# A change to a kernel

A Trainium2 kernel in raw Bass. Each change is traced through the code before it is run; then its result is given, and at the end why.

## The inputs

From the reference program:

~~~python
kernel_name = 'mk_conv_preact_d2_conv_nchw64_r2_24f79a'
~~~

The reference program's inputs, by name, type and shape:

~~~text
x: float32 [32, 32, 56, 56]
L0_conv_w: float32 [32, 32, 3, 3]
L0_conv_gamma: float32 [32]
L0_conv_beta: float32 [32]
L0_conv_bn_mean: float32 [32]
L0_conv_bn_var: float32 [32]
L1_conv_wp_a: float32 [18, 32, 3, 3]
L1_conv_bp_a: float32 [18]
L1_conv_wc_a: float32 [32, 32, 3, 3]
L1_conv_w1_a: float32 [32, 32, 1, 1]
L1_conv_b1_a: float32 [32]
L1_conv_wp_p: float32 [18, 32, 3, 3]
L1_conv_bp_p: float32 [18]
L1_conv_wc_p: float32 [32, 32, 3, 3]
L1_conv_w1_p: float32 [32, 32, 1, 1]
L1_conv_b1_p: float32 [32]
L1_conv_w0: float32 [32, 32, 5, 5]
L1_conv_b0: float32 [32]
~~~

## The kernel

This version passes the check below. Parts that the changes do not touch are left out, as marked.

~~~python
import numpy as np
import concourse.bass as bass
from concourse import mybir
from contextlib import ExitStack
F32 = mybir.dt.float32
BF16 = mybir.dt.bfloat16
U32 = mybir.dt.uint32
ALU = mybir.AluOpType
ACT = mybir.ActivationFunctionType
AX = mybir.AxisListType
B, C, H, W = 32, 32, 56, 56
KW = W // 2 + 1
IMG = H * W
TAPS = 9
NB = 2
QB = 4
NQ = B // QB
PB = 2
PH = PB * H
ZP = 60
SPX = H * KW
QPX = QB * SPX
T = -(-QPX // 128)
NK = NB * T
SLOTS = 6
NU = NK // SLOTS
HALF = SLOTS // 2
OFF = 2 * TAPS
PT = OFF + C
PTP = 64
ROW = KW * C
TX, TY = H + 1, KW + 1
CELLS = TX * TY
CELL = 4 * C
CG = 4
NG = C // CG
RB = 7
RFILLS = H // RB
RPX = RB * W
CFILLS = RFILLS // 2
EPS_GN = 1e-5
EPS_SPEC = 1e-8
LEVELS = 15.0
MAGIC = float(2 ** 23)
PI = float(np.pi)
TWO_PI_HI = 6.28125
TWO_PI_LO = float(2 * np.pi - 6.28125)
PI_BELOW = 3.1415925
KWG = -(-KW // 4)
O_COLS = [0, 7, 14, 22, KW]
OFILLS = len(O_COLS) - 1
WCOLS = W + 1
W_CUTS = [round(i * WCOLS / 16) for i in range(17)]
FAR = -1e30
OWN = {0: [("index1", 0)]}
BACK = {0: [("back0", 0)], 1: [("back0", 1)], 2: [("back0", 2)], 3: [("back0", 3), ("back1", 0)],
        4: [("back1", 1)], 5: [("back1", 2)], 6: [("back1", 3)]}
FRONT = {7: [("l0", 0), ("l0", 1)], 8: [("fft0", 0)], 9: [("fft0", 1)], 10: [("fft0", 2)], 11: [("fft0", 3)],
         12: [("fft1", 0)], 13: [("fft1", 1)], 14: [("fft1", 2)], 15: [("fft1", 3), ("index0", 0)]}
PROLOGUE = [("l0", 0), ("l0", 1), ("fft0", 0), ("fft0", 1), ("fft0", 2), ("fft0", 3),
            ("fft1", 0), ("fft1", 1), ("fft1", 2), ("index0", 0), ("start", 0), ("fft1", 3)]
EPILOGUE = [("back0", 0), ("back0", 1), ("back0", 2), ("back0", 3),
            ("back1", 0), ("back1", 1), ("back1", 2), ("back1", 3)]
FILLS = {("l0", 0): RFILLS, ("fft", 0): 8 + 4, ("fft", 2): KWG + 2 * OFILLS, ("fft", 3): KWG + 2 * OFILLS,
         ("back", 1): NG // 2 + NG // 2 + 16, ("back", 2): CFILLS}
def fills(name, step):
    return FILLS.get((name.rstrip("01") if name != "l0" else name, step), 0)
def gap_steps(gap, has_back, has_front):
    out = []
    for table, ahead, used in ((OWN, 0, True), (BACK, -1, has_back), (FRONT, 1, has_front)):
        if used:
            out += [(name, ahead, step) for name, step in table.get(gap, [])]
    return out
def iteration_fills(has_back, has_front):
    return sum(fills(n, s) for g in range(NU) for n, _, s in gap_steps(g, has_back, has_front))
PROLOGUE_FILLS = sum(fills(n, s) for n, s in PROLOGUE)
DVE_L0, DVE_FFT, DVE_IDX, DVE_BACK = 21, 13, 11, 10
ACT_BACK = 2
def build(nc, a):
    x_rows = a["x"].rearrange("b c h w -> (b c) (h w)")
    out_rows = a["out"].rearrange("b c h w -> (b c) (h w)")
    x1_d = nc.dram_tensor("x1_d", (B * C, IMG), F32, kind="Internal").ap()
    xg_d = nc.dram_tensor("xg_d", (B, C, H, W), F32, kind="Internal").ap()
    table_d = nc.dram_tensor("table_d", (2 * NB * QB * CELLS, CELL), F32, kind="Internal").ap()
    off_d = nc.dram_tensor("off_d", (NB, 128 * T, OFF), F32, kind="Internal").ap()
    point_d = nc.dram_tensor("point_d", (NB, B * H, ROW), F32, kind="Internal").ap()
    def_d = nc.dram_tensor("def_d", (NB, 128 * T * C), F32, kind="Internal").ap()
    table_v = table_d.rearrange("(s x y) k -> s x y k", s=2 * NB * QB, x=TX)
    ctx = ExitStack()
    with ctx:
        def sb(name, shape, dt=F32):
            return ctx.enter_context(nc.sbuf_tensor(name, shape, dt))
        def sem(name):
            return ctx.enter_context(nc.semaphore(name))
        f1 = sb("f1", [H, 2 * H])
        f2 = sb("f2", [2 * W, 2, 4 * KW])
        i1 = sb("i1", [PH, 2, 2 * PH])
        i2 = sb("i2", [CG * KW, 2, CG * W])
        ident = sb("ident", [128, 128])
        pos_wh = sb("pos_wh", [3, PTP])
        pos_ww = sb("pos_ww", [2, PTP])
        pos_h = sb("pos_h", [3, PH])
        pos_w = sb("pos_w", [2, KW])
        cell0 = sb("cell0", [128, T])
        cell_sum = sb("cell_sum", [128, T])
        w_off = sb("w_off", [128, NB, 4, PTP])
        b_off = sb("b_off", [2 * PTP, NB])
        w_def = sb("w_def", [3 * C, NB, 3, C])
# ... lines 109 to 111 left out
        sign_w = sb("sign_w", [128, TAPS, 128], BF16)
        bn_scale = sb("bn_scale", [128, 1])
        bn_bias = sb("bn_bias", [128, 1])
        small = sb("small", [128, 16])
        stats = sb("stats", [128, 7, 6])
        ones = sb("ones", [128, 128])
        gath = sb("gath", [128, SLOTS, TAPS * CELL])
# ... lines 119 to 124 left out
        US = 18000
        u = sb("u", [128, US])
        def areas():
            at = [0]
            def take(parts, n):
                at[0] += n
                assert at[0] <= US, at[0]
                return u[0:parts, at[0] - n:at[0]]
            return take
        zeros = gath[:, :, :].rearrange("p s n -> p (s n)")[:, 0:TY * CELL]
# ... lines 135 to 145 left out
        s_map = [take(PH, 32 * C) for _ in range(NB)]
# ... lines 147 to 151 left out
        s_off = [take(PH, KW * OFF).rearrange("p (w o) -> p w o", w=KW) for _ in range(NB)]
# ... lines 153 to 165 left out
        k_x = take(PB * C, IMG)
        ring = [ctx.enter_context(nc.psum_tensor(f"ring{i}", [128, 512], F32)) for i in range(2)]
        ps_xt = [ctx.enter_context(nc.psum_tensor(f"ps_xt{i}", [128, 512], F32)) for i in range(2)]
        ps_def = ctx.enter_context(nc.psum_tensor("ps_def", [128, 512], F32))
        consts_in = sem("consts_in")
        setup_out = sem("setup_out")
        zeros_ready = sem("zeros_ready")
        turn = [sem("pool_turn"), sem("dve_turn")]
        zeroed = sem("zeroed")
        setup_dve = sem("setup_dve")
        setup_act = sem("setup_act")
        setup_sum = sem("setup_sum")
        stage_open = sem("stage_open")
        ring_full = [sem(f"ring_full{i}") for i in range(2)]
        ring_free = [sem(f"ring_free{i}") for i in range(2)]
# ... lines 181 to 195 left out
        map_ready = [sem("amp_ready"), sem("pha_ready")]
# ... lines 197 to 199 left out
        off_out = [sem("off_out0"), sem("off_out1")]
        off_in = sem("off_in")
        index_done = sem("index_done")
        parts_in = sem("parts_in")
# ... lines 204 to 216 left out
        chain_back = sem("chain_back")
        achain_back = sem("achain_back")
        gathered = [sem(f"gathered{i}") for i in range(SLOTS)]
        idx_ready = sem("idx_ready")
        weighted = sem("weighted")
        xo_ready = sem("xo_ready")
        xt_full = sem("xt_full")
# ... lines 224 to 227 left out
        def wait(eng, s, n):
            if not (isinstance(n, int) and n <= 0):
                eng.wait_ge(s, n)
        def chained(eng, s, per, inst):
            n = [0]
            def link(ins=None):
                if ins is None:
                    assert n[0] == per, (s, n[0], per)
                    return
                n[0] += 1
                ins.then_inc(s, 1)
                eng.wait_ge(s, inst * per + n[0])
            return link
        def stage_no(q, name):
            order = ("back0", "back1", "l0", "fft0", "fft1")
            if name not in order:
                return None
            n = order.index(name)
            if isinstance(q, int) and q <= 0:
                return 3 * (q + 1) + n - 2
            if isinstance(q, int) and q == NQ:
                return 5 * NQ - 2 + n
            return q * 5 + 1 + n
        def full(eng, b0, n):
            wait(eng, ring_full[n % 2], b0 + n // 2 + 1)
            return ring[n % 2]
        def free(eng, b0, n):
            wait(eng, ring_free[n % 2], b0 + n // 2)
            return ring[n % 2]
        FX, FK = 0, 8
        FZ, FO, FT = 0, KWG, KWG + OFILLS
        BY, BA, BZ, BO = 0, NG // 2, NG, 0
# ... lines 260 to 273 left out
        def program(eng, mid, stage):
            done = 0
            for name, step in PROLOGUE:
                if name == "start":
                    mid.start()
                else:
                    stage(name, 0, step, stage_no(-1, name), done // 2)
                    done += fills(name, step)
            walk(0, False, True, mid, stage)
            with eng.Fori(1, NQ - 1) as q:
                walk(q, True, True, mid, stage)
            walk(NQ - 1, True, False, mid, stage)
            done += iteration_fills(False, True) + (NQ - 2) * iteration_fills(True, True)
            done += iteration_fills(True, False)
            for name, step in EPILOGUE:
                stage(name, NQ - 1, step, stage_no(NQ, name), done // 2)
                done += fills(name, step)
        block = ctx.enter_context(nc.Block())
        @block.gpsimd
        def _(pool):
            pool.wait_ge(zeroed, NB * QB * 16)
            with pool.Fori(0, NQ) as q:
                with pool.Fori(0, NU) as g:
                    for s in range(SLOTS):
                        pool.wait_ge(idx_ready, q * NK + g * SLOTS + s + 1)
                        pool.sem_inc(turn[0], 1)
                        for n in range(TAPS):
                            pool.indirect_dma_start(
                                gath[:, s, n * CELL:(n + 1) * CELL], None, table_d[:, :],
                                bass.IndirectOffsetOnAxis(idx_slot[:, s, n:n + 1], 0)).then_inc(gathered[s], 16)
        @block.sync
        def _(sp):
            loads = [(f1, "f1"), (f2, "f2"), (i1, "i1"), (i2, "i2"), (ident, "ident"), (pos_wh, "pos_wh"),
                     (pos_ww, "pos_ww"), (pos_h, "pos_h"), (pos_w, "pos_w"), (cell0, "cell0"), (cell_sum, "cell_sum"), (w_off, "w_off"), (b_off, "b_off"), (w_def, "w_def"),
                     (w5, "w5"), (b5, "b5"), (bnp, "bnp")]
            for tile, name in loads:
                sl = tuple(slice(None) for _ in tile.shape)
# ... lines 311 to 323 left out
            def stage(name, f, step, no, b0):
# ... lines 325 to 337 left out
                elif name[:3] == "fft":
# ... lines 339 to 360 left out
                    else:
                        br = step - 2
                        last = FT + OFILLS - 1
                        sp.wait_ge(ring_free[last % 2], b0 + last // 2 + 1)
                        px = pr * PB * SPX
                        sp.dma_start(off_d[br, px:px + PB * SPX, :].rearrange("(p w) o -> p w o", w=KW),
                                     s_off[br]).then_inc(off_out[br], 16)
                        sp.dma_start(point_d[br, bass.ds(first * H, PH), :].rearrange("p (w o) -> p w o", w=KW),
                                     s_pt[br]).then_inc(off_out[br], 16)
                        if step == 3:
                            for i in range(NB):
                                sp.wait_ge(table_out[i], m * 128 + 128)
                                sp.wait_ge(off_out[i], m * 32 + 32)
                            sp.sem_inc(stage_open, 1)
                elif name[:5] == "index":
                    br = int(name[5])
                    i = f * 2 + br
                    sp.wait_ge(table_out[br], f * 256 + 256)
                    sp.wait_ge(off_out[br], f * 64 + 64)
                    wait(sp, index_done, i)
                    sp.dma_start(n_pos, off_d[br].rearrange("(p t) o -> p t o", t=T)).then_inc(off_in, 16)
                    sp.wait_ge(off_in, i * 16 + 16)
                else:
                    pr = int(name[4])
                    m = f * 2 + pr
                    rows = f * 128 + pr * PB * C
                    if step == 0:
                        r0 = f * (QB * H) + pr * PH
                        sp.wait_ge(def_out, f * 32 + 32)
                        sp.dma_start(k_am[:, 0:ROW], point_d[0, bass.ds(r0, PH), :]).then_inc(parts_in, 16)
                        sp.dma_start(k_ph[:, ROW:], point_d[1, bass.ds(r0, PH), :]).then_inc(parts_in, 16)
                        lo = pr * PB * SPX * C
                        for br, dst in ((0, k_am[:, ROW:]), (1, k_ph[:, 0:ROW])):
                            sp.dma_start(dst, def_d[br, lo:lo + PH * ROW].rearrange("(p n) -> p n", p=PH))\
                                .then_inc(parts_in, 16)
                        sp.dma_start(k_x, x1_d[bass.ds(rows, PB * C), :]).then_inc(x1_in, 16)
                    elif step == 3:
                        sp.wait_ge(sum_ready, m + 1)
# ... lines 399 to 401 left out
            def store_deform(q, br):
                sp.wait_ge(def_ready, q * (2 * NU) + (br + 1) * (NU))
                sp.dma_start(def_d[br].rearrange("(p n) -> p n", p=128),
                             deform[:, br * T:(br + 1) * T, :].rearrange("p t c -> p (t c)")).then_inc(def_out, 16)
            def mid(q, g, n):
                if isinstance(g, int) and g == NU - 1:
                    store_deform(q, 0)
                    store_deform(q, 1)
            mid.start = lambda: None
            program(sp, mid, stage)
        @block.tensor
        def _(pe):
            pe.wait_ge(consts_in, 16 * 18)
            pe.wait_ge(setup_dve, 1)
            nc.tensor.matmul(ps_def[:, 0:1], ones[:, :], small[:, 0:1], start=True, stop=True)\
                .then_inc(setup_sum, 1)
# ... lines 418 to 437 left out
            def mid(q, g0, n):
                br = [int(g0 > NU // 2)] * 2 if g0 != NU // 2 else [0, 1]
                if n == 1:
                    chunk_loop(q, g0, lambda h: br[h])
                else:
                    with pe.Fori(g0, g0 + n) as g:
                        chunk_loop(q, g, lambda h: br[h])
            mid.start = lambda: None
            def stage(name, f, step, no, b0):
# ... lines 447 to 460 left out
                elif name[:3] == "fft":
# ... lines 462 to 483 left out
                    if step >= 2:
# ... lines 485 to 494 left out
                        for i in range(OFILLS):
# ... lines 496 to 503 left out
                            for c2, (w0, w1) in enumerate(groups):
                                nc.tensor.matmul(
                                    bank[c2 * PTP:(c2 + 1) * PTP, 0:(w1 - w0) * PH], pos_wh[:, :],
                                    pos_h[:, :].unsqueeze(1).broadcast_to([3, w1 - w0, PH]), start=False, stop=False)
                            for c2, (w0, w1) in enumerate(groups):
                                ins = nc.tensor.matmul(
                                    bank[c2 * PTP:(c2 + 1) * PTP, 0:(w1 - w0) * PH], pos_ww[:, :],
                                    pos_w[:, w0:w1].unsqueeze(2).broadcast_to([2, w1 - w0, PH]),
                                    start=False, stop=True)
                            ins.then_inc(ring_full[(FO + i) % 2], 1)
                        pe.wait_ge(t_ready, m * (NB * OFILLS) + (br + 1) * OFILLS)
# ... lines 515 to 518 left out
                                ins = nc.tensor.transpose(bank[0:PH, n * 2 * PTP:n * 2 * PTP + k],
                                                          s_t[0:k, i, n * PH:(n + 1) * PH], ident[0:k, 0:k])
                            ins.then_inc(ring_full[(FT + i) % 2], 1)
                elif name[:4] == "back":
                    pr = int(name[4])
                    m = f * 2 + pr
                    if step == 1:
# ... lines 526 to 569 left out
        @block.scalar
        def _(act):
            cp = lambda out, in_: nc.scalar.activation(out, in_, ACT.Copy)
            act.wait_ge(consts_in, 16 * 18)
            nc.scalar.activation(sign_w[:, :, :].rearrange("p t o -> p (t o)"), l_x[:, 0:TAPS * 128], ACT.Sign)
            nc.scalar.activation(l_t[:, 1920:1920 + TAPS * 128], l_x[:, 0:TAPS * 128], ACT.Abs).then_inc(setup_act, 1)
            act.wait_ge(setup_dve, 1)
# ... lines 577 to 591 left out
            def mid(q, g0, n):
                if g0 == 0:
                    wait(act, def_out, q * 32)
                if n == 1:
                    chunk_loop(q, g0)
                else:
                    with act.Fori(g0, g0 + n) as g:
                        chunk_loop(q, g)
            mid.start = lambda: None
            def stage(name, f, step, no, b0):
# ... lines 602 to 617 left out
                elif name[:3] == "fft":
# ... lines 619 to 645 left out
                    else:
# ... lines 647 to 651 left out
                               bank[:, 0:n * PH].rearrange("p (m b h) -> p m b h", m=n, b=PB)).then_inc(z_ready, 1)
                            act.wait_ge(z_ready, m * (NB * KWG) + br * KWG + i + 1)
                            act.sem_inc(ring_free[(FZ + i) % 2], 1)
                        for i in range(OFILLS):
                            bank = full(act, b0, FO + i)
                            last_half = (O_COLS[i + 1] - O_COLS[i] - 4) * PH
                            if last_half == 4 * PH:
                                ins = nc.scalar.activation(s_t[:, i, :], bank[:, 0:4 * PH], ACT.Identity,
                                                           bias=b_off[:, br:br + 1])
# ... lines 661 to 673 left out
                                cp(s_off[br][:, lo:hi, :], ps[:, c2, 0:hi - lo, 0:OFF])
                                ins = cp(s_pt[br][:, lo:hi, :], ps[:, c2, 0:hi - lo, OFF:PT])
                            ins.then_inc(ring_free[(FT + i) % 2], 1)
                elif name[:4] == "back":
                    pr = int(name[4])
                    m = f * 2 + pr
                    if step == 0:
# ... lines 681 to 722 left out
        def _(dve):
            v = nc.vector
            dve.wait_ge(setup_act, 1)
            v.memset(zeros, 0.0)
            v.memset(l_t[:, 0:1500 + 420], 0.0).then_inc(zeros_ready, 1)
            v.memset(ones[:, :], 1.0)
            v.tensor_reduce(small[:, 0:1], l_t[:, 1920:1920 + TAPS * 128], AX.X, ALU.add)
            v.tensor_scalar(small[:, 2:3], bnp[:, 3:4], 1e-5, None, ALU.add).then_inc(setup_dve, 1)
            dve.wait_ge(setup_act, 2)
            n = [1]
            def step1(ins):
                n[0] += 1
                ins.then_inc(setup_dve, 1)
                dve.wait_ge(setup_dve, n[0])
# ... lines 737 to 765 left out
            def fill_slot(s, k):
                src = idx_all[:, k, :] if isinstance(k, int) else idx_all[:, bass.ds(k, 1), :].rearrange(
                    "p a n -> p (a n)")
                v.tensor_copy(idx_slot[:, s, :], src).then_inc(idx_ready, 1)
            def mid(q, g0, n):
                if n == 1:
                    last = isinstance(q, int) and q == NQ - 1 and g0 == NU - 1
                    chunk_loop(q, g0, None if last else (lambda g: (g + 1) % NU * SLOTS))
                else:
                    with dve.Fori(g0, g0 + n) as g:
                        chunk_loop(q, g, lambda g: None)
            def start():
                for s in range(SLOTS):
                    fill_slot(s, s)
            mid.start = start
            def rstd(link, n_th, f):
                dve.sem_inc(turn[1], 1)
                link(v.bn_aggr(small[:, 10:12], stats[:, :, :].rearrange("p a b -> p (a b)")))
                link(v.tensor_scalar(small[:, 5:6], small[:, 11:12], EPS_GN, None, ALU.add))
                dve.sem_inc(var_ready, 1)
                dve.wait_ge(std_ready, f * 2 + n_th + 1)
                link(v.reciprocal(small[:, 8:9], small[:, 6:7]))
                link(v.tensor_scalar(small[:, 7:8], small[:, 8:9], small[:, 8:9], small[:, 5:6], ALU.mult, ALU.mult))
                link(v.tensor_scalar(small[:, 7:8], small[:, 7:8], -0.5, 1.5, ALU.mult, ALU.add))
                link(v.tensor_tensor(small[:, 8:9], small[:, 8:9], small[:, 7:8], ALU.mult))
            def stage(name, f, step, no, b0):
# ... lines 792 to 860 left out
                        link(v.tensor_tensor(s_map[1][:, 2 * C:(2 + KW) * C], s_at, s_mx, ALU.mult))
                        link()
                        dve.sem_inc(map_ready[1], 1)
                elif name[:5] == "index":
                    br = int(name[5])
                    i = f * 2 + br
                    link = chained(dve, chain_idx[br], DVE_IDX - br, f)
# ... lines 868 to 870 left out
                    X, Y = slice(0, TAPS), slice(TAPS, OFF)
# ... lines 872 to 888 left out
                else:
                    pr = int(name[4])
                    m = f * 2 + pr
                    if step == 0:
                        link = chained(dve, chain_back, DVE_BACK, m)
                        v.memset(k_a[:, 0:2, :], 0.0)
                        v.memset(k_a[:, 2 + W:, :], 0.0)
                        dve.wait_ge(parts_in, m * 64 + 64)
                        link(v.tensor_scalar(k_k, k_ph, 1 / (2 * PI), 1.5 * MAGIC, ALU.mult, ALU.add))
                        link(v.tensor_scalar(k_k, k_k, 1.5 * MAGIC, None, ALU.subtract))
                        link(v.scalar_tensor_tensor(k_ph, k_k, -TWO_PI_HI, k_ph, ALU.mult, ALU.add))
# ... lines 900 to 921 left out
def constants():
    def trig(n, m):
        k = np.outer(np.arange(n), np.arange(m)) % H
        c, s = np.cos(2 * np.pi * k / H), np.sin(2 * np.pi * k / H)
        c[(k == 14) | (k == 42)] = 0.0
        s[(k == 0) | (k == 28)] = 0.0
        return c, s
# ... lines 929 to 948 left out
    out["ident"] = np.eye(128)
    px = np.arange(128 * T)
    inside = px < QPX
    b, r = np.divmod(px, SPX)
    a3, b3 = np.divmod(np.arange(TAPS), 3)
    si, sj = (a3 == 2) * 1.0, (b3 == 2) * 1.0
    pos_wh, pos_ww = np.zeros((3, PTP)), np.zeros((2, PTP))
    pos_wh[:, 0:TAPS] = np.ones(TAPS), FAR * si, a3 - si
    pos_wh[2, TAPS:OFF] = b3 - sj
    pos_ww[:, TAPS:OFF] = np.ones(TAPS), FAR * sj
    rows, cols = np.tile(np.arange(H), PB), np.arange(KW)
    out["pos_wh"], out["pos_ww"] = pos_wh, pos_ww
    out["pos_h"] = np.stack([rows, rows == 0, np.ones(PH)])
    out["pos_w"] = np.stack([cols, cols == 0])
    out["cell_sum"] = 2 * np.where(inside, b * CELLS, 0).reshape(128, T) + NB * QB * CELLS
    out["cell0"] = np.where(inside, b * CELLS, 0).reshape(128, T) + NB * QB * CELLS
    return {k: np.ascontiguousarray(v, dtype=np.float32) for k, v in out.items()}
def layouts(inputs):
# ... lines 967 to 973 left out
    out["bnp"] = np.stack([np.tile(f["L0_conv_" + n], QB) for n in ("gamma", "beta", "bn_mean", "bn_var")], 1)
    w_off = np.zeros((4, C, NB, 4, PTP), np.float32)
    b_off = np.zeros((2, PTP, NB), np.float32)
    w_def = np.zeros((3, C, NB, 3, C), np.float32)
    for br, s in enumerate("ap"):
        wp, w1, wc = f["L1_conv_wp_" + s], f["L1_conv_w1_" + s], f["L1_conv_wc_" + s]
        for n in range(TAPS):
            a3, b3 = divmod(n, 3)
            for ch in (n, TAPS + n):
                for dh in range(3):
                    for dw in range(3):
                        e, g = dh - 1 - (a3 == 2) + 2, dw - 1 - (b3 == 2) + 2
                        w_off[g, :, br, e, ch] = wp[ch, :, dh, dw]
            w_def[b3, :, br, a3, :] = wc[:, :, (a3 + 1) % 3, (b3 + 1) % 3].T
        w_off[2, :, br, 2, OFF:PT] = w1[:, :, 0, 0].T
        b_off[:, 0:OFF, br] = f["L1_conv_bp_" + s]
        b_off[:, OFF:PT, br] = f["L1_conv_b1_" + s]
    out["w_off"] = w_off.reshape(128, NB, 4, PTP)
    out["b_off"] = b_off.reshape(2 * PTP, NB)
    out["w_def"] = w_def.reshape(3 * C, NB, 3, C)
    w5 = np.zeros((4, C, 5, 2, C), np.float32)
    w0 = f["L1_conv_w0"]
    for g in range(4):
        w5[g, :, :, 0, :] = w0[:, :, :, g].transpose(1, 2, 0)
    w5[3, :, :, 1, :] = w0[:, :, :, 4].transpose(1, 2, 0)
    out["w5"] = w5.reshape(128, 5, 2, C)
    out["b5"] = np.tile(f["L1_conv_b0"], 2 * PB).reshape(2 * PB * C, 1)
    return {k: np.ascontiguousarray(v) for k, v in out.items()}
def kernel(**inputs):
    import concourse.bacc as bacc
    from concourse.bass_utils import run_bass_kernel_spmd
    nc = bacc.Bacc("TRN2", target_bir_lowering=False, num_devices=1)
    arrays = {**layouts(inputs), **constants()}
    aps = {n: nc.dram_tensor("in_" + n, v.shape, mybir.dt.from_np(v.dtype), kind="ExternalInput").ap()
           for n, v in arrays.items()}
    aps["out"] = nc.dram_tensor("out_0", (B, C, H, W), F32, kind="ExternalOutput").ap()
    build(nc, aps)
    r = run_bass_kernel_spmd(nc, [{"in_" + n: v for n, v in arrays.items()}], core_ids=[0])
    return r.results[0]["out_0"]
~~~

## The check

Each version is built for the chip and then run in the instruction-level simulator with its race detector on. The run must end, and the outputs must be finite and agree with the reference within bounds. A version can fail by a data race, a semaphore race, a deadlock, NaN or inf, wrong values, a read of memory that it has not written, or a refusal by the build. The simulator fills memory that was never written with NaN and refuses most reads of bytes that still belong to an earlier tile. The race detector takes semaphore waits and drains, with what follows from them, as order. Queue order serves between TensorE's matmuls and transposes, except in the row-tile case below; on another engine it does not order a compute instruction's write after an earlier compute instruction's read, whatever the distance. It also counts as data races, when nothing orders them, two engines on one PSUM bank and 32-partition quadrant, reads included; two matmuls from different row tiles of one tiling mode into one bank and quadrant; and two Pool instructions in which different Q7 cores both read or both write the same 16 partitions, the cores being counted from each operand's start partition. A wait on an engine's compute instruction covers its earlier compute instructions. Most reads of SBUF or PSUM bytes last written under another tensor's name are refused, padding included.

## Change 1, to the kernel above

~~~diff
--- before.py
+++ after.py
@@ -19,7 +19,13 @@
 PH = PB * H
 ZP = 60
 SPX = H * KW
-QPX = QB * SPX
+SAMPLED, ORDER = 2, (0, 1, 3, 2)
+SB, SBC = 2, 7
+SC = SB * SBC
+SN = SBC * H
+SUNITS = NB * SB * TAPS
+SR = 3
+QPX = (QB - 1) * SPX + H * (KW - SC)
 T = -(-QPX // 128)
 NK = NB * T
 SLOTS = 6
@@ -55,8 +61,10 @@
 OWN = {0: [("index1", 0)]}
 BACK = {0: [("back0", 0)], 1: [("back0", 1)], 2: [("back0", 2)], 3: [("back0", 3), ("back1", 0)],
         4: [("back1", 1)], 5: [("back1", 2)], 6: [("back1", 3)]}
-FRONT = {7: [("l0", 0), ("l0", 1)], 8: [("fft0", 0)], 9: [("fft0", 1)], 10: [("fft0", 2)], 11: [("fft0", 3)],
-         12: [("fft1", 0)], 13: [("fft1", 1)], 14: [("fft1", 2)], 15: [("fft1", 3), ("index0", 0)]}
+FRONT = {6: [("l0", 0), ("l0", 1)], 7: [("fft0", 0)], 8: [("fft0", 1)], 9: [("fft0", 2)], 10: [("fft0", 3)],
+         11: [("fft1", 0)], 12: [("fft1", 1)], 13: [("fft1", 2), ("index0", 0)], 14: [("fft1", 3)]}
+UNITS = (1, 3, 3, 1, 3, 3, 1, 3, 1, 4, 4, 3, 1, 3, 2)
+assert sum(UNITS) == SUNITS and sum(UNITS[:13]) >= SUNITS // 2
 PROLOGUE = [("l0", 0), ("l0", 1), ("fft0", 0), ("fft0", 1), ("fft0", 2), ("fft0", 3),
             ("fft1", 0), ("fft1", 1), ("fft1", 2), ("index0", 0), ("start", 0), ("fft1", 3)]
 EPILOGUE = [("back0", 0), ("back0", 1), ("back0", 2), ("back0", 3),
@@ -64,9 +72,11 @@
 FILLS = {("l0", 0): RFILLS, ("fft", 0): 8 + 4, ("fft", 2): KWG + 2 * OFILLS, ("fft", 3): KWG + 2 * OFILLS,
          ("back", 1): NG // 2 + NG // 2 + 16, ("back", 2): CFILLS}
 def fills(name, step):
+    if name == "samp":
+        return 8 * len(step)
     return FILLS.get((name.rstrip("01") if name != "l0" else name, step), 0)
 def gap_steps(gap, has_back, has_front):
-    out = []
+    out = [("samp", 0, range(sum(UNITS[:gap]), sum(UNITS[:gap + 1])))]
     for table, ahead, used in ((OWN, 0, True), (BACK, -1, has_back), (FRONT, 1, has_front)):
         if used:
             out += [(name, ahead, step) for name, step in table.get(gap, [])]
@@ -85,6 +95,7 @@
     off_d = nc.dram_tensor("off_d", (NB, 128 * T, OFF), F32, kind="Internal").ap()
     point_d = nc.dram_tensor("point_d", (NB, B * H, ROW), F32, kind="Internal").ap()
     def_d = nc.dram_tensor("def_d", (NB, 128 * T * C), F32, kind="Internal").ap()
+    samp_d = nc.dram_tensor("samp_d", (2, NB, H, SC * C), F32, kind="Internal").ap()
     table_v = table_d.rearrange("(s x y) k -> s x y k", s=2 * NB * QB, x=TX)
     ctx = ExitStack()
     with ctx:
@@ -97,10 +108,10 @@
         i1 = sb("i1", [PH, 2, 2 * PH])
         i2 = sb("i2", [CG * KW, 2, CG * W])
         ident = sb("ident", [128, 128])
-        pos_wh = sb("pos_wh", [3, PTP])
-        pos_ww = sb("pos_ww", [2, PTP])
-        pos_h = sb("pos_h", [3, PH])
-        pos_w = sb("pos_w", [2, KW])
+        pos_wh = sb("pos_wh", [128, PTP])
+        pos_ww = sb("pos_ww", [128, PTP])
+        pos_h = sb("pos_h", [128, PH])
+        pos_w = sb("pos_w", [128, KW])
         cell0 = sb("cell0", [128, T])
         cell_sum = sb("cell_sum", [128, T])
         w_off = sb("w_off", [128, NB, 4, PTP])
@@ -112,6 +123,16 @@
         sign_w = sb("sign_w", [128, TAPS, 128], BF16)
         bn_scale = sb("bn_scale", [128, 1])
         bn_bias = sb("bn_bias", [128, 1])
+        w_samp = sb("w_samp", [128, NB, TAPS, C])
+        y_less = sb("y_less", [128, 8])
+        x_less = sb("x_less", [PH, 1])
+        fold = sb("fold", [128, C])
+        samp_x = sb("samp_x", [PH, NB, 32 * C])
+        samp_p = sb("samp_p", [128, NB, SB * SN])
+        tent_x = sb("tent_x", [PH, 2, SN])
+        tent_y = sb("tent_y", [128, SR, 4, SN])
+        samp_t = sb("samp_t", [128, SN])
+        samp_s = sb("samp_s", [H, 2, SBC * C])
         small = sb("small", [128, 16])
         stats = sb("stats", [128, 7, 6])
         ones = sb("ones", [128, 128])
@@ -166,11 +187,13 @@
         k_x = take(PB * C, IMG)
         ring = [ctx.enter_context(nc.psum_tensor(f"ring{i}", [128, 512], F32)) for i in range(2)]
         ps_xt = [ctx.enter_context(nc.psum_tensor(f"ps_xt{i}", [128, 512], F32)) for i in range(2)]
+        ps_x, ps_y, ps_acc = (ctx.enter_context(nc.psum_tensor(n, [128, 512], F32))
+                              for n in ("ps_x", "ps_y", "ps_acc"))
         ps_def = ctx.enter_context(nc.psum_tensor("ps_def", [128, 512], F32))
         consts_in = sem("consts_in")
         setup_out = sem("setup_out")
         zeros_ready = sem("zeros_ready")
-        turn = [sem("pool_turn"), sem("dve_turn")]
+        turn = [sem("pool_turn"), sem("dve_turn"), sem("sp_turn")]
         zeroed = sem("zeroed")
         setup_dve = sem("setup_dve")
         setup_act = sem("setup_act")
@@ -217,6 +240,20 @@
         chain_back = sem("chain_back")
         achain_back = sem("achain_back")
         gathered = [sem(f"gathered{i}") for i in range(SLOTS)]
+        samp_in = sem("samp_in")
+        px_full = sem("px_full")
+        px_used = sem("px_used")
+        py_full = sem("py_full")
+        py_used = sem("py_used")
+        dx_made = sem("dx_made")
+        dy_made = sem("dy_made")
+        tx_ready = sem("tx_ready")
+        ty_ready = sem("ty_ready")
+        ty_used = sem("ty_used")
+        acc_copied = sem("acc_copied")
+        fold_full = sem("fold_full")
+        samp_ready = sem("samp_ready")
+        samp_out = [sem("samp_out0"), sem("samp_out1")]
         idx_ready = sem("idx_ready")
         weighted = sem("weighted")
         xo_ready = sem("xo_ready")
@@ -304,7 +341,8 @@
         @block.sync
         def _(sp):
             loads = [(f1, "f1"), (f2, "f2"), (i1, "i1"), (i2, "i2"), (ident, "ident"), (pos_wh, "pos_wh"),
-                     (pos_ww, "pos_ww"), (pos_h, "pos_h"), (pos_w, "pos_w"), (cell0, "cell0"), (cell_sum, "cell_sum"), (w_off, "w_off"), (b_off, "b_off"), (w_def, "w_def"),
+                     (pos_ww, "pos_ww"), (pos_h, "pos_h"), (pos_w, "pos_w"),
+                     (w_samp, "w_samp"), (y_less, "y_less"), (x_less, "x_less"), (fold, "fold"), (cell0, "cell0"), (cell_sum, "cell_sum"), (w_off, "w_off"), (b_off, "b_off"), (w_def, "w_def"),
                      (w5, "w5"), (b5, "b5"), (bnp, "bnp")]
             for tile, name in loads:
                 sl = tuple(slice(None) for _ in tile.shape)
@@ -362,24 +400,39 @@
                         br = step - 2
                         last = FT + OFILLS - 1
                         sp.wait_ge(ring_free[last % 2], b0 + last // 2 + 1)
-                        px = pr * PB * SPX
-                        sp.dma_start(off_d[br, px:px + PB * SPX, :].rearrange("(p w) o -> p w o", w=KW),
-                                     s_off[br]).then_inc(off_out[br], 16)
+                        def store_off(px, part, w0):
+                            n = H * (KW - w0)
+                            sp.dma_start(off_d[br, px:px + n, :].rearrange("(p w) o -> p w o", w=KW - w0),
+                                         s_off[br][part:part + H, w0:, :]).then_inc(off_out[br], 16)
+                        for b in range(PB):
+                            n = pr * PB + b
+                            store_off(ORDER.index(n) * SPX, b * H, SC if n == SAMPLED else 0)
                         sp.dma_start(point_d[br, bass.ds(first * H, PH), :].rearrange("p (w o) -> p w o", w=KW),
                                      s_pt[br]).then_inc(off_out[br], 16)
                         if step == 3:
                             for i in range(NB):
                                 sp.wait_ge(table_out[i], m * 128 + 128)
-                                sp.wait_ge(off_out[i], m * 32 + 32)
+                                sp.wait_ge(off_out[i], m * 48 + 48)
                             sp.sem_inc(stage_open, 1)
+                elif name == "samp":
+                    for s in step:
+                        if s % TAPS == TAPS - 1:
+                            i = s // TAPS
+                            n = f * (NB * SB) + i
+                            br, batch = i // SB, i % SB
+                            sp.wait_ge(samp_ready, n + 1)
+                            sp.sem_inc(turn[2], 1)
+                            sp.dma_start(samp_d[bass.ds(f % 2, 1), br, :, batch * SBC * C:(batch + 1) * SBC * C]
+                                         .rearrange("a h n -> (a h) n"), samp_s[:, i % 2, :]).then_inc(samp_out[i % 2], 16)
                 elif name[:5] == "index":
                     br = int(name[5])
                     i = f * 2 + br
                     sp.wait_ge(table_out[br], f * 256 + 256)
-                    sp.wait_ge(off_out[br], f * 64 + 64)
+                    sp.wait_ge(off_out[br], f * 96 + 96)
                     wait(sp, index_done, i)
                     sp.dma_start(n_pos, off_d[br].rearrange("(p t) o -> p t o", t=T)).then_inc(off_in, 16)
                     sp.wait_ge(off_in, i * 16 + 16)
+                    sp.sem_inc(turn[2], 1)
                 else:
                     pr = int(name[4])
                     m = f * 2 + pr
@@ -389,10 +442,20 @@
                         sp.wait_ge(def_out, f * 32 + 32)
                         sp.dma_start(k_am[:, 0:ROW], point_d[0, bass.ds(r0, PH), :]).then_inc(parts_in, 16)
                         sp.dma_start(k_ph[:, ROW:], point_d[1, bass.ds(r0, PH), :]).then_inc(parts_in, 16)
-                        lo = pr * PB * SPX * C
+                        for i in range(2):
+                            sp.wait_ge(samp_out[i], f * (NB * SB // 2 * 16) + NB * SB // 2 * 16)
                         for br, dst in ((0, k_am[:, ROW:]), (1, k_ph[:, 0:ROW])):
-                            sp.dma_start(dst, def_d[br, lo:lo + PH * ROW].rearrange("(p n) -> p n", p=PH))\
-                                .then_inc(parts_in, 16)
+                            for b in range(PB):
+                                n = pr * PB + b
+                                w0 = SC if n == SAMPLED else 0
+                                lo, size = ORDER.index(n) * SPX * C, H * (KW - w0) * C
+                                sp.dma_start(dst[b * H:(b + 1) * H, w0 * C:],
+                                             def_d[br, lo:lo + size].rearrange("(p n) -> p n", p=H))\
+                                    .then_inc(parts_in, 16)
+                                if n == SAMPLED:
+                                    sp.dma_start(dst[b * H:(b + 1) * H, 0:SC * C],
+                                                 samp_d[bass.ds(f % 2, 1), br].rearrange("a h n -> (a h) n"))\
+                                        .then_inc(parts_in, 16)
                         sp.dma_start(k_x, x1_d[bass.ds(rows, PB * C), :]).then_inc(x1_in, 16)
                     elif step == 3:
                         sp.wait_ge(sum_ready, m + 1)
@@ -411,7 +474,7 @@
             program(sp, mid, stage)
         @block.tensor
         def _(pe):
-            pe.wait_ge(consts_in, 16 * 18)
+            pe.wait_ge(consts_in, 16 * 22)
             pe.wait_ge(setup_dve, 1)
             nc.tensor.matmul(ps_def[:, 0:1], ones[:, :], small[:, 0:1], start=True, stop=True)\
                 .then_inc(setup_sum, 1)
@@ -504,11 +567,11 @@
                             for c2, (w0, w1) in enumerate(groups):
                                 nc.tensor.matmul(
                                     bank[c2 * PTP:(c2 + 1) * PTP, 0:(w1 - w0) * PH], pos_wh[:, :],
-                                    pos_h[:, :].unsqueeze(1).broadcast_to([3, w1 - w0, PH]), start=False, stop=False)
+                                    pos_h[:, :].unsqueeze(1).broadcast_to([128, w1 - w0, PH]), start=False, stop=False)
                             for c2, (w0, w1) in enumerate(groups):
                                 ins = nc.tensor.matmul(
                                     bank[c2 * PTP:(c2 + 1) * PTP, 0:(w1 - w0) * PH], pos_ww[:, :],
-                                    pos_w[:, w0:w1].unsqueeze(2).broadcast_to([2, w1 - w0, PH]),
+                                    pos_w[:, w0:w1].unsqueeze(2).broadcast_to([128, w1 - w0, PH]),
                                     start=False, stop=True)
                             ins.then_inc(ring_full[(FO + i) % 2], 1)
                         pe.wait_ge(t_ready, m * (NB * OFILLS) + (br + 1) * OFILLS)
@@ -519,6 +582,52 @@
                                 ins = nc.tensor.transpose(bank[0:PH, n * 2 * PTP:n * 2 * PTP + k],
                                                           s_t[0:k, i, n * PH:(n + 1) * PH], ident[0:k, 0:k])
                             ins.then_inc(ring_full[(FT + i) % 2], 1)
+                elif name == "samp":
+                    def positions(s):
+                        u_n = f * SUNITS + s
+                        br, batch, tap = s // (SB * TAPS), s // TAPS % SB, s % TAPS
+                        if s % (SB * TAPS) == 0:
+                            pe.wait_ge(samp_in, f * NB + br + 1)
+                        at = samp_p[:, br, batch * SN:(batch + 1) * SN]
+                        wait(pe, px_used, u_n)
+                        nc.tensor.matmul(ps_x[0:PH, 0:SN], ident[:, tap:tap + 1].broadcast_to([128, PH]), at,
+                                         start=True, stop=True).then_inc(px_full, 1)
+                        wait(pe, py_used, u_n)
+                        nc.tensor.matmul(ps_y[:, 0:SN], ident[:, TAPS + tap:TAPS + tap + 1]
+                                         .broadcast_to([128, 128]), at, start=True, stop=True).then_inc(py_full, 1)
+                    def weighted_sum(s, base, h):
+                        br, tap = s // (SB * TAPS), s % TAPS
+                        if tap == 0 and h == 0:
+                            wait(pe, samp_ready, f * (NB * SB) + s // TAPS)
+                        pe.wait_ge(ring_free[1], base + 2 * h + 2)
+                        for j in range(4):
+                            ins = nc.tensor.matmul(ps_acc[j * C:(j + 1) * C, 0:SN], w_samp[:, br, tap, :],
+                                                   tent_y[:, (2 * s + h) % SR, j, :],
+                                                   start=(tap == 0 and h == 0), stop=(tap == TAPS - 1 and h == 1))
+                        ins.then_inc(ty_used, 1)
+                    for s in step:
+                        base = b0 + (s - step[0]) * 4
+                        br = s // (SB * TAPS)
+                        if s == step[0]:
+                            positions(s)
+                        pe.wait_ge(tx_ready, f * SUNITS + (s + 1))
+                        for g in range(8):
+                            bank = free(pe, base, g)
+                            nc.tensor.matmul(bank[:, 0:SN], samp_x[:, br, g * 128:(g + 1) * 128],
+                                             tent_x[:, s % 2, :], start=True, stop=True)\
+                                .then_inc(ring_full[g % 2], 1)
+                            if g == 5:
+                                weighted_sum(s, base, 0)
+                        if s + 1 in step:
+                            positions(s + 1)
+                        weighted_sum(s, base, 1)
+                        if s % TAPS == TAPS - 1:
+                            pe.wait_ge(acc_copied, f * (NB * SB) + s // TAPS + 1)
+                            for w0 in range(SBC):
+                                ins = nc.tensor.matmul(ps_acc[0:H, w0 * C:(w0 + 1) * C],
+                                                       samp_t[:, w0 * H:(w0 + 1) * H], fold[:, :],
+                                                       start=True, stop=True)
+                            ins.then_inc(fold_full, 1)
                 elif name[:4] == "back":
                     pr = int(name[4])
                     m = f * 2 + pr
@@ -570,7 +679,7 @@
         @block.scalar
         def _(act):
             cp = lambda out, in_: nc.scalar.activation(out, in_, ACT.Copy)
-            act.wait_ge(consts_in, 16 * 18)
+            act.wait_ge(consts_in, 16 * 22)
             nc.scalar.activation(sign_w[:, :, :].rearrange("p t o -> p (t o)"), l_x[:, 0:TAPS * 128], ACT.Sign)
             nc.scalar.activation(l_t[:, 1920:1920 + TAPS * 128], l_x[:, 0:TAPS * 128], ACT.Abs).then_inc(setup_act, 1)
             act.wait_ge(setup_dve, 1)
@@ -652,8 +761,21 @@
                                bank[:, 0:n * PH].rearrange("p (m b h) -> p m b h", m=n, b=PB)).then_inc(z_ready, 1)
                             act.wait_ge(z_ready, m * (NB * KWG) + br * KWG + i + 1)
                             act.sem_inc(ring_free[(FZ + i) % 2], 1)
+                        if pr == SAMPLED // PB:
+                            act.wait_ge(map_ready[1], m + 1)
+                            cp(samp_x[0:H, br, :], s_map[br][0:H, :])
                         for i in range(OFILLS):
                             bank = full(act, b0, FO + i)
+                            if pr == SAMPLED // PB and i < SB:
+                                for c2, (w0, n) in enumerate(((0, 4), (4, SBC - 4))):
+                                    part = slice(c2 * PTP, c2 * PTP + OFF)
+                                    lo = i * SN + w0 * H
+                                    ins = nc.scalar.activation(
+                                        samp_p[0:OFF, br, lo:lo + n * H].rearrange("p (w h) -> p w h", w=n),
+                                        bank[part, 0:n * PH].rearrange("p (w n) -> p w n", w=n)[:, :, 0:H],
+                                        ACT.Identity, bias=b_off[part, br:br + 1])
+                                if i == SB - 1:
+                                    ins.then_inc(samp_in, 1)
                             last_half = (O_COLS[i + 1] - O_COLS[i] - 4) * PH
                             if last_half == 4 * PH:
                                 ins = nc.scalar.activation(s_t[:, i, :], bank[:, 0:4 * PH], ACT.Identity,
@@ -674,6 +796,38 @@
                                 cp(s_off[br][:, lo:hi, :], ps[:, c2, 0:hi - lo, 0:OFF])
                                 ins = cp(s_pt[br][:, lo:hi, :], ps[:, c2, 0:hi - lo, OFF:PT])
                             ins.then_inc(ring_free[(FT + i) % 2], 1)
+                elif name == "samp":
+                    for s in step:
+                        u_n = f * SUNITS + s
+                        act.wait_ge(px_full, u_n + 1)
+                        nc.scalar.activation(tent_x[:, s % 2, :], ps_x[0:PH, 0:SN], ACT.Abs, bias=x_less[:, :])\
+                            .then_inc(dx_made, 1)
+                        act.wait_ge(dx_made, u_n + 1)
+                        act.sem_inc(px_used, 1)
+                        nc.scalar.activation(tent_x[:, s % 2, :], tent_x[:, s % 2, :], ACT.Relu, scale=-1.0,
+                                             bias=ones[0:PH, 0:1]).then_inc(tx_ready, 1)
+                        act.wait_ge(py_full, u_n + 1)
+                        for h in range(2):
+                            slot = (2 * s + h) % SR
+                            wait(act, ty_used, f * (2 * SUNITS) + (2 * s + h + 1 - SR))
+                            for j in range(4):
+                                ins = nc.scalar.activation(tent_y[:, slot, j, :], ps_y[:, 0:SN], ACT.Abs,
+                                                           bias=y_less[:, 4 * h + j:4 * h + j + 1])
+                            ins.then_inc(dy_made, 1)
+                            act.wait_ge(dy_made, f * (2 * SUNITS) + (2 * s + h + 1))
+                            if h == 1:
+                                act.sem_inc(py_used, 1)
+                            half = tent_y[:, slot, :, :].rearrange("p j n -> p (j n)")
+                            nc.scalar.activation(half, half, ACT.Relu, scale=-1.0, bias=ones[:, 0:1])\
+                                .then_inc(ty_ready, 1)
+                        if s % TAPS == TAPS - 1:
+                            i = s // TAPS
+                            n = f * (NB * SB) + i
+                            act.wait_ge(ty_used, f * (2 * SUNITS) + (2 * s + 2))
+                            cp(samp_t[:, :], ps_acc[:, 0:SN]).then_inc(acc_copied, 1)
+                            act.wait_ge(fold_full, n + 1)
+                            wait(act, samp_out[i % 2], f * (NB * SB // 2 * 16) + i // 2 * 16)
+                            cp(samp_s[:, i % 2, :], ps_acc[0:H, 0:SBC * C]).then_inc(samp_ready, 1)
                 elif name[:4] == "back":
                     pr = int(name[4])
                     m = f * 2 + pr
@@ -726,6 +880,8 @@
             v.memset(zeros, 0.0)
             v.memset(l_t[:, 0:1500 + 420], 0.0).then_inc(zeros_ready, 1)
             v.memset(ones[:, :], 1.0)
+            v.memset(samp_x[:, :, :], 0.0)
+            v.memset(samp_p[:, :, :], 0.0)
             v.tensor_reduce(small[:, 0:1], l_t[:, 1920:1920 + TAPS * 128], AX.X, ALU.add)
             v.tensor_scalar(small[:, 2:3], bnp[:, 3:4], 1e-5, None, ALU.add).then_inc(setup_dve, 1)
             dve.wait_ge(setup_act, 2)
@@ -861,6 +1017,14 @@
                         link(v.tensor_tensor(s_map[1][:, 2 * C:(2 + KW) * C], s_at, s_mx, ALU.mult))
                         link()
                         dve.sem_inc(map_ready[1], 1)
+                elif name == "samp":
+                    for s in step:
+                        for g in range(8):
+                            if g % 4 == 0:
+                                dve.wait_ge(ty_ready, f * (2 * SUNITS) + (2 * s + g // 4 + 1))
+                            bank = full(dve, b0 + (s - step[0]) * 4, g)
+                            tents = tent_y[:, (2 * s + g // 4) % SR, g % 4, :]
+                            v.tensor_tensor(tents, tents, bank[:, 0:SN], ALU.mult).then_inc(ring_free[g % 2], 1)
                 elif name[:5] == "index":
                     br = int(name[5])
                     i = f * 2 + br
@@ -893,7 +1057,7 @@
                         link = chained(dve, chain_back, DVE_BACK, m)
                         v.memset(k_a[:, 0:2, :], 0.0)
                         v.memset(k_a[:, 2 + W:, :], 0.0)
-                        dve.wait_ge(parts_in, m * 64 + 64)
+                        dve.wait_ge(parts_in, f * (6 + 8) * 16 + (6 + 8 * pr) * 16)
                         link(v.tensor_scalar(k_k, k_ph, 1 / (2 * PI), 1.5 * MAGIC, ALU.mult, ALU.add))
                         link(v.tensor_scalar(k_k, k_k, 1.5 * MAGIC, None, ALU.subtract))
                         link(v.scalar_tensor_tensor(k_ph, k_k, -TWO_PI_HI, k_ph, ALU.mult, ALU.add))
@@ -949,17 +1113,21 @@
     out["ident"] = np.eye(128)
     px = np.arange(128 * T)
     inside = px < QPX
-    b, r = np.divmod(px, SPX)
+    b = np.array(ORDER)[np.minimum(px // SPX, QB - 1)]
+    out["y_less"] = 1.0 - 4 * np.arange(8)[None, :] - (np.arange(128) // C)[:, None]
+    out["x_less"] = -1.0 - np.arange(PH)[:, None]
+    out["fold"] = np.tile(np.eye(C), (4, 1))
     a3, b3 = np.divmod(np.arange(TAPS), 3)
     si, sj = (a3 == 2) * 1.0, (b3 == 2) * 1.0
-    pos_wh, pos_ww = np.zeros((3, PTP)), np.zeros((2, PTP))
-    pos_wh[:, 0:TAPS] = np.ones(TAPS), FAR * si, a3 - si
+    pos_wh, pos_ww = np.zeros((128, PTP)), np.zeros((128, PTP))
+    pos_wh[0:3, 0:TAPS] = np.ones(TAPS), FAR * si, a3 - si
     pos_wh[2, TAPS:OFF] = b3 - sj
-    pos_ww[:, TAPS:OFF] = np.ones(TAPS), FAR * sj
+    pos_ww[0:2, TAPS:OFF] = np.ones(TAPS), FAR * sj
     rows, cols = np.tile(np.arange(H), PB), np.arange(KW)
     out["pos_wh"], out["pos_ww"] = pos_wh, pos_ww
-    out["pos_h"] = np.stack([rows, rows == 0, np.ones(PH)])
-    out["pos_w"] = np.stack([cols, cols == 0])
+    out["pos_h"], out["pos_w"] = np.zeros((128, PH)), np.zeros((128, KW))
+    out["pos_h"][0:3] = rows, rows == 0, np.ones(PH)
+    out["pos_w"][0:2] = cols, cols == 0
     out["cell_sum"] = 2 * np.where(inside, b * CELLS, 0).reshape(128, T) + NB * QB * CELLS
     out["cell0"] = np.where(inside, b * CELLS, 0).reshape(128, T) + NB * QB * CELLS
     return {k: np.ascontiguousarray(v, dtype=np.float32) for k, v in out.items()}
@@ -975,6 +1143,7 @@
     w_off = np.zeros((4, C, NB, 4, PTP), np.float32)
     b_off = np.zeros((2, PTP, NB), np.float32)
     w_def = np.zeros((3, C, NB, 3, C), np.float32)
+    w_samp = np.zeros((4, C, NB, TAPS, C), np.float32)
     for br, s in enumerate("ap"):
         wp, w1, wc = f["L1_conv_wp_" + s], f["L1_conv_w1_" + s], f["L1_conv_wc_" + s]
         for n in range(TAPS):
@@ -984,6 +1153,7 @@
                     for dw in range(3):
                         e, g = dh - 1 - (a3 == 2) + 2, dw - 1 - (b3 == 2) + 2
                         w_off[g, :, br, e, ch] = wp[ch, :, dh, dw]
+            w_samp[:, :, br, n, :] = wc[:, :, (a3 + 1) % 3, (b3 + 1) % 3].T
             w_def[b3, :, br, a3, :] = wc[:, :, (a3 + 1) % 3, (b3 + 1) % 3].T
         w_off[2, :, br, 2, OFF:PT] = w1[:, :, 0, 0].T
         b_off[:, 0:OFF, br] = f["L1_conv_bp_" + s]
@@ -991,6 +1161,7 @@
     out["w_off"] = w_off.reshape(128, NB, 4, PTP)
     out["b_off"] = b_off.reshape(2 * PTP, NB)
     out["w_def"] = w_def.reshape(3 * C, NB, 3, C)
+    out["w_samp"] = w_samp.reshape(128, NB, TAPS, C)
     w5 = np.zeros((4, C, 5, 2, C), np.float32)
     w0 = f["L1_conv_w0"]
     for g in range(4):
~~~

### Trace

**Step 1. Hunks in order.**
- Constants: `QPX` becomes (QB-1)·SPX + H·(KW-SC), and `SAMPLED`, `ORDER`, `SB`, `SBC`, `SR`, `SUNITS` are new.
- `FRONT` moves up, and `UNITS` gives every gap sampling work.
- `fills` and `gap_steps` learn `samp`.
- `samp_d` is new in DRAM. The four `pos_*` tiles grow to 128 partitions. Ten SBUF tiles are new.
- PSUM gains `ps_x`, `ps_y`, `ps_acc`. There are 15 new semaphores and `turn[2]`.
- SP: four more loads, split `off_d` stores, a `samp` stage, counts of 48 and 96, and split reads of `def_d` and `samp_d`.
- PE: `consts_in` 22, K=128 position matmuls, `samp` stage.
- ACT: `samp_x`, `samp_p`, `samp` stage.
- DVE: two memsets, `samp` stage, new `parts_in` count.
- Host: `ORDER`, `y_less`, `x_less`, `fold`, `w_samp`, zero padded positions.

**Step 2. Schedule constants.** SPX = 1624 and SC = 14, so QPX = 4872 + 840 = 5712. Then T = 45, NK = 90, NU = 15. Chunk 7 covers 42..47 and splits 3/3 at 45, which fits `[0, 1]` at `NU // 2` = 7. `UNITS` sums to 36 = `SUNITS`, with 31 in the first 13 gaps, so both asserts hold. Every unit makes 8 fills, so `done // 2` stays whole.

**Step 3. Index order.** Is `index0` for the next quad ready for the refill of chunk 14? It sits in gap 13, after `("fft1", 2)`. The refills of chunk 13 use 84..89, in branch 1, while `index0` rewrites branch 0. The prologue already runs `index0` before `("fft1", 3)`. The body of `walk` is left out.

**Step 4. Loads and PSUM.** The list held 17 loads against a count of 18, so one more lies in left-out lines. Four new ones give 22, matching `16 * 22`. PSUM is 2+2+3+1 = 8 banks, an exact fit.

**Step 5. SBUF.** New bytes are about 2304 + 8192 + 6272 + 3136 + 18816 + 1568 + 1792, some 42 KB. `u` is 72000 and `gath` 27648. Lines 119 to 124 are left out, so the total cannot be formed.

**Step 6. off_d and off_out.** Each pair and branch issues two image stores and one point store, 48. `m * 48 + 48` and `f * 96 + 96` agree. Image 2 is at `ORDER.index(2)` = 3, so px = 4872 with 840 rows, ending at 5712. `cell0` maps px//1624 = 3 to image 2. The tail of 48 rows must be filled by setup lines that are left out.

**Step 7. parts_in.** Pair 0 issues 2 + 4 = 6; pair 1 issues 2 + 4 + 2 = 8. The wait is f·224 + 96, then f·224 + 224. These are full totals.

**Step 8. New reads of s_map.** ACT copies `s_map[br][0:H, :]` after `map_ready[1]`. Column 0 must be defined. `w_off` has g from 0 to 3 over windows starting at w, so the offset convolution already needs columns 0..31. Could DVE overwrite the map during the copy? The copy precedes ACT's last transposed evacuations. SP waits `ring_free[last % 2]` for those before its stores, and `stage_open` comes after `off_out`. The gate of the next stage on `stage_open` is in left-out lines.

**Step 9. Writes of samp_p and samp_x.** Values for the next quad land in branch 0 at gap 13, when units 0..17 are over (31 done before it). Branch 1 is written in gap 14 after units 34 and 35. There ACT has waited `ty_used` for 2·35+2, behind every PE read. Partitions not copied hold the DVE memset zeros, ordered by `setup_dve`. Groups 0..4 and 4..7 fill 392 columns per batch.

**Step 10. Positions.** Unit 0 needs no px wait; unit 1 waits `px_used` 1, raised after `dx_made` 1; unit 35 waits 35. `py_used` follows the second half's `dy_made`. Each bank has one writer and one reader at a time. `tent_x[s % 2]` is rewritten only after px_full of s, and those matmuls follow all fills of s-1 on PE.

**Step 11. tent_y ring.** Half c = 2s+h uses slot c % 3 and waits `ty_used` at c-2, so half c-3 was consumed. c=0..2 skip the wait; c=3 waits 1; c=71 waits 69. 72 is a multiple of 3, so the slots continue over the quad boundary. DVE waits `ty_ready` 2s+1 at g=0 and 2s+2 at g=4. PE's `weighted_sum` waits `ring_free[1]` at base+2 and base+4, meaning products g=3 and g=7 done, with earlier DVE ones covered.

**Step 12. Can this lock?** PE in unit s issues fills up to g=5, needing DVE on g=3, which needs half 0. DVE's g=4 needs half 1, which needs `ty_used` 2s-1, given in unit s-1. At the last tap PE calls `positions(s + 1)` first if `s + 1` is in the step; its waits are met by ACT before ACT blocks on `ty_used` 2s+2. PE then sends the sum, waits `acc_copied`, folds, and ACT goes on at `fold_full`. No cycle appears.

**Step 13. ring_free has DVE and ACT increments.** PE refills a bank only after the count of all its earlier fills, so one fill per bank is outstanding and counts arrive in order.

**Step 14. Accumulation flags.** `start` is set at tap 0, h 0 for each j, and each j is its own 32-partition quadrant. The Trainium skill's PSUM page makes the zero region bank × quadrant, so the four groups do not clear each other. The folds set `start` each time on disjoint columns; only bits are cleared, so earlier columns keep their data. All have K=128, one row tile. The next tap 0 waits `samp_ready`.

**Step 15. samp_s and samp_d.** ACT waits `samp_out[i % 2]` for 0 then 16 (plus 32f) before reusing a slot. Only one DMA per semaphore is in flight. SP waits 32f+32 before reading; unit 8 falls in gap 4, after both waits at gaps 0 and 3. Writes at f+2 come after ACT work that follows the `parts_in` wait. `f % 2` on a loop value is for the builder.

**Step 16. Arithmetic.** Row r is padded r+1: |pos-1-r|. Column y' holds padded y'-1: |pos+1-y'|, as `y_less` gives. FAR yields relu(1-1e30) = 0. Outside positions give zero, like a zero border. `w_samp` uses the same (a3+1)%3 rotation as `w_def`. The fold output is h by (w c), matching the destination columns 0..SC·C. DVE takes only one PSUM input, and ACT writes SBUF.

**Step 17. Weighing.** No fault follows from the printed lines. The riskiest new access is the in-place product in `tent_y`, closed by `pe.wait_ge(ring_free[1], base + 2 * h + 2)` with ACT's `ty_used` wait. What remains is left-out code: the SBUF total, the padding fill and hidden waits with old counts. The forecast is a pass.

Verdict before the run: it passes the check (chance of passing: 77 in 100).

### Result

The version passed the check.

## Why change 1 passed

A near version failed with a semaphore race:

~~~text
SemaphoreRace: Activation (I-13273) waits for semaphore $175 samp_out >= 16, which can be met by SP (I-380) (incremented it to 16) and also by SP (I-389) (incremented it to 32): on hardware the wait may pass after either.
~~~

From that version to this one (the hunks that bear on the fault; 12 others are left out):

~~~diff
--- before.py
+++ after.py
@@ -254,5 +254,5 @@
         fold_full = sem("fold_full")
         samp_ready = sem("samp_ready")
-        samp_out = sem("samp_out")
+        samp_out = [sem("samp_out0"), sem("samp_out1")]
         idx_ready = sem("idx_ready")
         weighted = sem("weighted")
@@ -422,6 +422,7 @@
                             br, batch = i // SB, i % SB
                             sp.wait_ge(samp_ready, n + 1)
+                            sp.sem_inc(turn[2], 1)
                             sp.dma_start(samp_d[bass.ds(f % 2, 1), br, :, batch * SBC * C:(batch + 1) * SBC * C]
-                                         .rearrange("a h n -> (a h) n"), samp_s[:, i % 2, :]).then_inc(samp_out, 16)
+                                         .rearrange("a h n -> (a h) n"), samp_s[:, i % 2, :]).then_inc(samp_out[i % 2], 16)
                 elif name[:5] == "index":
                     br = int(name[5])
@@ -441,5 +443,6 @@
                         sp.dma_start(k_am[:, 0:ROW], point_d[0, bass.ds(r0, PH), :]).then_inc(parts_in, 16)
                         sp.dma_start(k_ph[:, ROW:], point_d[1, bass.ds(r0, PH), :]).then_inc(parts_in, 16)
-                        sp.wait_ge(samp_out, f * (NB * SB * 16) + NB * SB * 16)
+                        for i in range(2):
+                            sp.wait_ge(samp_out[i], f * (NB * SB // 2 * 16) + NB * SB // 2 * 16)
                         for br, dst in ((0, k_am[:, ROW:]), (1, k_ph[:, 0:ROW])):
                             for b in range(PB):
@@ -824,5 +827,5 @@
                             cp(samp_t[:, :], ps_acc[:, 0:SN]).then_inc(acc_copied, 1)
                             act.wait_ge(fold_full, n + 1)
-                            wait(act, samp_out, n * 16 - 16)
+                            wait(act, samp_out[i % 2], f * (NB * SB // 2 * 16) + i // 2 * 16)
                             cp(samp_s[:, i % 2, :], ps_acc[0:H, 0:SBC * C]).then_inc(samp_ready, 1)
                 elif name[:4] == "back":
~~~

The weak place is how ACT learns that a slot of `samp_s` may be rewritten. `samp_s[:, i % 2, :]` has two slots, and SP stores each with its own DMA, so the stores of sums 0 and 1 can be in flight together.

The near version counted both on one `samp_out` and had ACT run `wait(act, samp_out, n * 16 - 16)`. For n = 2 that is 16. Its message names that wait as satisfiable by SP I-380 or SP I-389; these are likely the stores of n = 0 and n = 1. A count of 16 did not say which slot was free. The message says that the wait may pass after either, and the Trainium skill's DMA page gives the same hazard: two DMAs in flight on one semaphore can fill each other's count, and its remedy is one semaphore per in-flight slot.

Here the store does `.then_inc(samp_out[i % 2], 16)`, and ACT waits `f * (NB * SB // 2 * 16) + i // 2 * 16`: 0, 0, 16, 16 for i = 0..3, plus 32 per quad. The store for i = 2 needs `samp_ready`, which ACT raises only after that wait, so just one store per semaphore is outstanding. SP's read of `samp_d` waits 32f + 32 on both, the full total.

The near version's other differing lines, such as `sp.sem_inc(turn[2], 1)`, are not tied to this message; their separate effect was not run.

The trace in hindsight. Step 15 decided it, and it holds. It names the slot reuse, the waits of 0 then 16 plus 32f, and one DMA per semaphore in flight, which is what the near version lacked. The last step, though, ranked the in-place product in `tent_y` as the riskiest access and did not mention `samp_out`.

The recounts hold: 5712 pixels, T = 45, 31 units before gap 13, 42080 bytes for the seven tiles that step 5 lists (`y_less`, `x_less` and `fold` add 164 more), 8 PSUM banks, and `parts_in` 96 and 224.

Steps 3, 5, 6 and 8 leaned on left-out lines: `walk`, the SBUF total, the filled tail of `off_d`, and the gate on `stage_open`. Step 15 left `f % 2` to the builder. The pass settles these for the check, not for the chip.

To carry over. When a change stores alternating buffer slots by DMA and a later wait frees one slot, check whether two stores can be in flight on the semaphore awaited; if so, and an increment that the wait does not count is ordered neither after the wait nor after the increments that it counts, the wait races, and a semaphore for each slot with its own count cures it.
